# A change to a kernel

A Trainium2 kernel in raw Bass. Each change is traced through the code before it is run; then its result is given, and at the end why.

## The inputs

From the reference program:

~~~python
kernel_name = 'mk_macaron_d1_jaxref_r4_137a34'
_drawn_inputs = setup_inputs
def setup_inputs(seed: int=0):
    np.random.seed(seed)
    _w = jnp.asarray
    def _L0_attn_setup():
        import jax, jax.numpy as jnp
        import numpy as np
        B, N, C = (4, 1370, 256)
        H, DH = (16, C // 16)
        N_ROPE = 1369
        def _rotate_half(x):
            x1, x2 = jnp.split(x, 2, axis=-1)
            return jnp.concatenate([-x2, x1], axis=-1)
        def _rope_apply(x, sin, cos):
            return x * cos + _rotate_half(x) * sin
        key = jax.random.key(seed)
        ks = jax.random.split(key, 7)
        return {'x': jax.random.normal(ks[0], (B, N, C), dtype=jnp.float32), 'sin': jax.random.normal(ks[1], (N_ROPE, DH), dtype=jnp.float32), 'cos': jax.random.normal(ks[2], (N_ROPE, DH), dtype=jnp.float32), 'w_qkv': jax.random.normal(ks[3], (C, 3 * C), dtype=jnp.float32) * C ** (-0.5), 'b_qkv': jax.random.normal(ks[4], (3 * C,), dtype=jnp.float32) * 0.02, 'w_proj': jax.random.normal(ks[5], (C, C), dtype=jnp.float32) * C ** (-0.5), 'b_proj': jax.random.normal(ks[6], (C,), dtype=jnp.float32) * 0.02}
    _L0_attn_in = _L0_attn_setup()
    def _L0_ffn_setup():
        import jax, jax.numpy as jnp
        import numpy as np
        B, T, D, F_FF, E, TOP_K = (8, 512, 256, 1024, 8, 2)
        CAP_FACTOR = 1.25
        key = jax.random.key(seed)
        ks = jax.random.split(key, 7)
        s = 0.02
        return {'x': jax.random.normal(ks[0], (B, T, D), dtype=jnp.float32), 'w_router': jax.random.normal(ks[1], (D, E), dtype=jnp.float32) * s, 'b_router': jnp.zeros((E,), dtype=jnp.float32), 'w1': jax.random.normal(ks[2], (E, D, F_FF), dtype=jnp.float32) * s, 'b1': jnp.zeros((E, F_FF), dtype=jnp.float32), 'w2': jax.random.normal(ks[3], (E, F_FF, D), dtype=jnp.float32) * s, 'b2': jnp.zeros((E, D), dtype=jnp.float32)}
    _L0_ffn_in = _L0_ffn_setup()
    _d = {'L0_attn_x': _L0_attn_in['x'], 'L0_attn_sin': _L0_attn_in['sin'], 'L0_attn_cos': _L0_attn_in['cos'], 'L0_attn_w_qkv': _L0_attn_in['w_qkv'], 'L0_attn_b_qkv': _L0_attn_in['b_qkv'], 'L0_attn_w_proj': _L0_attn_in['w_proj'], 'L0_attn_b_proj': _L0_attn_in['b_proj'], 'L0_ffn_w_router': _L0_ffn_in['w_router'], 'L0_ffn_b_router': _L0_ffn_in['b_router'], 'L0_ffn_w1': _L0_ffn_in['w1'], 'L0_ffn_b1': _L0_ffn_in['b1'], 'L0_ffn_w2': _L0_ffn_in['w2'], 'L0_ffn_b2': _L0_ffn_in['b2']}
    _x0 = _d['L0_attn_x']
    _d['L0_attn_x'] = jax.random.normal(jax.random.fold_in(jax.random.key(seed), 1), (2, 2048, 256), dtype=_x0.dtype)
    del _x0
    return _d
def setup_inputs(seed=0):
    import zlib
    import numpy as np
    out = dict(_drawn_inputs(seed))
    spreads = {'L0_ffn_b_router': (0.0, 0.1), 'L0_ffn_b1': (0.0, 0.318), 'L0_ffn_b2': (0.0, 0.1)}
    factors = {}
    for name, (base, spread) in spreads.items():
        noise = np.random.default_rng([zlib.crc32(name.encode()), seed]).standard_normal(out[name].shape)
        drawn = base * np.exp(spread * noise) if base else spread * noise
        out[name] = jnp.asarray(drawn.astype(out[name].dtype))
    for name, factor in factors.items():
        out[name] = (out[name] * factor).astype(out[name].dtype)
    return out
~~~

## The kernel

This version passes the check below. Parts that the changes do not touch are left out, as marked.

~~~python
from contextlib import ExitStack
import concourse.bass as bass
from concourse import mybir
F32, F32R, BF16, I32 = mybir.dt.float32, mybir.dt.float32r, mybir.dt.bfloat16, mybir.dt.int32
ALU = mybir.AluOpType
ACT = mybir.ActivationFunctionType
AX = mybir.AxisListType
P = 128
B, T, D = 2, 2048, 256
N = B * T
KD = D // P
H, DH = 16, 16
HALF = DH // 2
N_ROPE = 1369
PREFIX = T - N_ROPE
NE, FF = 8, 1024
KF = FF // P
CAP = int(1.25 * N / NE)
SLOT_TILES = CAP // P
TILES = N // P
CHUNK = 512
CT = CHUNK // P
NCH = N // CHUNK
BCH = T // CHUNK
ROW = D + 2
SLOTS = NE * CAP
EPS = 1e-5
NH = B * H
KT = T // P
PARTS = 3
SPLIT = 6
# ... lines 32 to 37 stand in the diff
HH = CAP // 2
def wait(eng, sem, value):
    if not isinstance(value, int) or value > 0:
        eng.wait_ge(sem, value)
def hold(eng, sem, value, passed):
    if not isinstance(value, int) or value > 0:
        eng.wait_ge(sem, value)
        eng.sem_inc(passed, 1)
class Norm:
    pass
class Steps:
    def __init__(self, eng, sem):
        self.eng, self.sem, self.base, self.n = eng, sem, 0, 0
    def add(self, ins):
        ins.then_inc(self.sem, 1)
        self.n += 1
    def settle(self):
        self.eng.wait_ge(self.sem, self.base + self.n)
    def settle_alone(self, passed):
        hold(self.eng, self.sem, self.base + self.n, passed)
    def restart(self, base):
        self.base, self.n = base, 0
def pair_loop(eng, steps, head, body, pairs):
# ... lines 61 to 63 left out
    per = steps.n - at if steps else 0
# ... lines 65 to 71 left out
def build(nc, x, sin, cos, w_qkv, b_qkv, w_proj, b_proj, w_router, b_router, w1, b1, w2, b2, out):
    ctx = ExitStack()
    def sem(name):
        return ctx.enter_context(nc.semaphore(name))
    def pair(name):
        return [sem(f"{name}{q}") for q in range(2)]
    def sb(scope, name, shape, dt=F32):
        return scope.enter_context(nc.sbuf_tensor(name, shape, dt))
    def ps(scope, name, shape, dt=F32):
# ... lines 81 to 87 left out
    with ctx:
# ... lines 89 to 94 left out
        before = sb(ctx, "before", [P, P], BF16)
# ... lines 96 to 123 left out
        def setup(scope):
# ... lines 125 to 160 left out
            def tensor(pe):
                pe.wait_ge(consts, 1)
                pe.wait_ge(first_loaded, 48)
                nc.tensor.transpose(start.bank, b1_nat[:], ident[0:NE * KF, 0:NE * KF]).then_inc(b1_turned, 1)
                pe.wait_ge(b1_out, 1)
            def scalar(act):
# ... lines 167 to 172 left out
                nc.scalar.activation(b1T[:], start.bank, ACT.Copy).then_inc(b1_out, 1)
# ... lines 174 to 258 left out
        def norm_stats(nb, steps, c, q):
            for j in range(CT):
                ins = nc.vector.bn_stats(nb.st[q][:, j, :], nb.x[:, bass.ds(c * CT + j, 1), :].rearrange("p a d -> p (a d)"))
            steps.add(ins)
            steps.settle_alone(passed[0])
            for j in range(CT):
                ins = nc.vector.bn_aggr(nb.mv[q][:, j, :], nb.st[q][:, j, :])
            ins.then_inc(nb.stats, 1)
# ... lines 267 to 271 left out
        def norm_apply(dve, nb, c, q):
            wait(dve, nb.turned, c - 1)
            dve.wait_ge(nb.stats, c + 1)
            dve.wait_ge(nb.rstd, c + 1)
            for j in range(CT):
                ins = nc.vector.tensor_scalar(nb.xn[q][:, j, :], nb.x[:, bass.ds(c * CT + j, 1), :].rearrange("p a d -> p (a d)"),
                                              nb.mv[q][:, j, 0:1], nb.rs[q][:, j:j + 1], ALU.subtract, ALU.mult)
            ins.then_inc(nb.normed, 1)
        def norm_turn(pe, nb, c, q):
            pe.wait_ge(nb.normed, c + 1)
            wait(pe, nb.xT_ready, c)
            for k in range(KD):
                for j in range(CT):
                    ins = nc.tensor.transpose(nb.pT[:, k, j * P:(j + 1) * P], nb.xn[q][:, j, k * P:(k + 1) * P], ident[:])
            ins.then_inc(nb.turned, 1)
# ... lines 287 to 289 left out
        def load_sums(sp, i, q, num, rcp, o_loaded):
            b, qc = i // 2, 2 * (i % 2) + q
            for k in range(KD):
                h0 = b * H + k * HT
                src = attn[bass.ds(h0 * 32, HT * 32), bass.ds(qc * CHUNK, CHUNK)]
                sp.dma_start(num[q][:, k], src.rearrange("(h r) t -> h r t", r=32)[:, 0:DH, :]).then_inc(o_loaded[q], 16)
                src = rden[bass.ds(h0, HT), bass.ds(qc * CHUNK, CHUNK)]
                sp.dma_start(rcp[q][:, k], src.unsqueeze(1).to_broadcast([HT, DH, CHUNK])).then_inc(o_loaded[q], 16)
# ... lines 298 to 300 left out
        def route(m, project, XR, start=None, num=None, rcp=None, o_loaded=None):
            tag = f"r{m}"
            with ExitStack() as scope:
# ... lines 304 to 307 left out
                eq = [sb(scope, f"eq{tag}{q}", [P, 2, CT, NE]) for q in range(2)]
# ... lines 309 to 332 left out
                routed, scattered = sem(f"routed{tag}"), pair(f"scattered{tag}")
# ... lines 334 to 344 left out
                def _(sp):
                    if not project:
                        def load(c, q, n):
                            wait(sp, x_loaded[q], 16 * n)
                            sp.dma_start(XR[:, bass.ds(c * CT, CT), :],
                                         x[bass.ds(c * CHUNK, CHUNK), :].rearrange("(t p) d -> p t d", p=P)).then_inc(x_loaded[q], 16)
# ... lines 351 to 367 left out
                    def store(c):
                        sp.wait_ge(x_ready, c + 1)
                        sp.dma_start(resid[m][bass.ds(c * CHUNK, CHUNK), :].rearrange("(t p) d -> p t d", p=P),
                                     XR[:, bass.ds(c * CT, CT), :]).then_inc(x_stored, 16)
                        hold(sp, x_stored, 16 * (c + 1), passed[2])
# ... lines 373 to 386 left out
                def _(pe):
                    def attend(c, q):
                        pe.wait_ge(o_made, c + 1)
                        wait(pe, x_ready, c)
                        for j in range(CT):
                            for k in range(KD):
                                ins = nc.tensor.matmul(pY[:, j // 2, j % 2, :], onT[q][:, k, j * P:(j + 1) * P], wp[:, k, :],
                                                       start=(k == 0), stop=(k == KD - 1))
                            if j % 2:
                                ins.then_inc(projected, 1)
                    def score(c, q):
                        pe.wait_ge(nb.xT_ready, c + 1)
                        wait(pe, masked, c - 1)
                        for j in range(CT):
                            for k in range(KD):
                                ins = nc.tensor.matmul(pL[q][:, j, :], nb.xT[q][:, k, j * P:(j + 1) * P], wr[:, k, :],
# ... lines 403 to 420 left out
                    def body(i, last):
                        for q in range(2):
                            c = 2 * i + q
                            if project and not last:
                                attend(c + 2, q)
                            if not (last and q):
                                norm_turn(pe, nb, c + 1, 1 - q)
                            prefix(c, q)
                            if not (last and q):
                                score(c + 1, 1 - q)
                    pair_loop(pe, None, head, body, NCH // 2)
                @block.scalar
                def _(act):
                    def evacuate(c, q):
                        wait(act, logits, c - 1)
                        norm_evacuate(act, nb, c, q)
                    def body(i, last):
                        for q in range(2):
                            c = 2 * i + q
                            if not (last and q):
                                evacuate(c + 1, 1 - q)
                            act.wait_ge(less_made, c + 1)
                            nc.scalar.activation(ex[q][:], less[q][:], ACT.Exp).then_inc(exped, 1)
                            act.wait_ge(nb.normed, c + 1)
                            wait(act, scattered[q], 128 * i)
                            nc.scalar.activation(rows[q][:, :, :, 0:D], nb.xn[q][:].unsqueeze(1).to_broadcast([P, 2, CT, D]),
                                                 ACT.Copy).then_inc(row_copied, 1)
# ... lines 448 to 462 left out
                    def body(i, last):
                        for q in range(2):
                            if not last:
                                norm_rstd(pool, nb, 2 * i + q + 2, q)
                            scatter(2 * i + q, q)
# ... lines 468 to 478 left out
                def _(dve):
                    steps = Steps(dve, steps_sem)
                    def divide(c, q, n):
                        dve.wait_ge(o_loaded[q], 64 * (n + 1))
                        wait(dve, projected, 2 * (c - 1))
                        nc.vector.tensor_tensor(out=onT[q][:], in0=num[q], in1=rcp[q], op=ALU.mult).then_inc(o_made, 1)
                    def residual(c, q, n):
# ... lines 486 to 488 left out
                        for g in range(2):
                            dve.wait_ge(projected, 2 * c + g + 1)
                            xs = XR[:, bass.ds(c * CT + 2 * g, 2), :]
                            ins = nc.vector.tensor_tensor(out=xs, in0=pY[:, g], in1=xs, op=ALU.add)
                        ins.then_inc(x_ready, 1)
# ... lines 494 to 520 left out
                    def place(c, q, n):
# ... lines 522 to 544 left out
                        wait(dve, scattered[q], 128 * n)
# ... lines 546 to 557 left out
                    def normalise(c, q):
                        wait(dve, row_copied, c - 1)
# ... lines 560 to 574 left out
                    def body(i, last):
                        for q in range(2):
                            c = 2 * i + q
                            if project and not last:
                                divide(c + 2, q, i + 1)
                            if not (last and q):
                                normalise(c + 1, 1 - q)
                            choose(c, q)
                            if not last:
                                residual(c + 2, q, i + 1)
                                norm_stats(nb, steps, c + 2, q)
                            place(c, q, i)
                            if project and isinstance(i, int) and c == 0:
                                dve.wait_ge(den_loaded, 16)
                                nc.vector.reciprocal(den[:], den[:]).then_inc(den_inv, 1)
                    pair_loop(dve, steps, head, body, NCH // 2)
        def experts(m):
            tag = f"e{m}"
            with ExitStack() as scope:
# ... lines 594 to 608 left out
                x_in, x_turned, x_out = pair(f"x_in{tag}"), sem(f"x_turned{tag}"), sem(f"x_out{tag}")
# ... lines 610 to 618 left out
                NG = len(GROUPS)
# ... lines 620 to 627 left out
                    def body(i):
                        for q in range(2):
                            e = 2 * i + q + 2
                            sp.wait_ge(added, 16 * SLOT_TILES * (e - 1))
                            load_slots(e, q)
                            sp.wait_ge(o_out, SLOT_TILES * (e - 1))
                            load_weights(sp, e, q)
# ... lines 635 to 641 left out
                def _(pe):
                    def turn(e, q, n, g0, g1):
                        pe.wait_ge(x_in[q], 16 * (n + 1))
                        for g in range(g0, g1):
                            a, b = GROUPS[g]
                            wait(pe, x_out, NG * e + g - 1)
                            for j in range(a, b):
                                for k in range(KD):
                                    ins = nc.tensor.transpose(pX[:, (NG * q + g) % 2, k, (j - a) * P:(j - a + 1) * P],
                                                              XE[q][:, j, k * P:(k + 1) * P], ident[:])
                            ins.then_inc(x_turned, 1)
                    def up(e):
                        pe.wait_ge(w1_lo, e + 1)
                        pe.wait_ge(x_out, NG * (e + 1))
                        for f in range(KF):
                            wait(pe, g_made, KF * e + f - 1)
                            for h in range(2):
                                for k in range(KD):
                                    for n, (a, b) in enumerate(PASSES):
                                        ins = nc.tensor.matmul(pH[:, f % 2, h, 0:HH], W1s[a][:, k, f * P:(f + 1) * P],
                                                               XT[b][:, k, h * HH:(h + 1) * HH],
                                                               start=(k == 0 and n == 0), stop=(k == KD - 1 and n == 2))
                            ins.then_inc(h_made, 1)
                    def down(e, q, j0, j1):
                        pe.wait_ge(w2_lo, e + 1)
                        for j in range(j0, j1):
                            wait(pe, o_out, SLOT_TILES * e + j - 1)
                            for f in range(KF):
                                if j == 0:
                                    pe.wait_ge(h_out, KF * e + f + 1)
                                for n, (a, b) in enumerate(PASSES):
                                    ins = nc.tensor.matmul(pO[:, (SLOT_TILES * q + j) % 2, 0:D], hid[b][:, f, j * P:(j + 1) * P],
                                                           W2s[a][:, f, :], start=(f == 0 and n == 0), stop=(f == KF - 1 and n == 2))
                            ins.then_inc(o_made, 1)
                    def body(i, last):
                        for q in range(2):
                            e = 2 * i + q
                            up(e)
                            if not (last and q):
                                turn(e + 1, 1 - q, i + q, 0, 2)
                            down(e, q, 0, 1)
                            if not (last and q):
                                turn(e + 1, 1 - q, i + q, 2, NG)
                            down(e, q, 1, SLOT_TILES)
# ... lines 686 to 690 left out
                def _(act):
                    def high1(e, q, n):
                        act.wait_ge(w_loaded[q], 48 * (n + 1 + (NE // 2) * m))
                        wait(act, h_made, KF * e)
                        nc.scalar.activation(W1s[0][:], W1[q][:], ACT.Copy).then_inc(w1_hi, 1)
                    def body(i, last):
                        for q in range(2):
# ... lines 698 to 700 left out
                            for f in range(KF):
                                act.wait_ge(h_made, KF * e + f + 1)
                                wait(act, h_out, KF * e + f - HRING + 1)
                                nc.scalar.activation(hf[f % HRING][:].rearrange("p (h c) -> p h c", h=2), pH[:, f % 2, :, 0:HH],
                                                     ACT.Gelu, bias=b1c[q][:, f:f + 1]).then_inc(g_made, 1)
                                if f == 1:
                                    wait(act, o_made, SLOT_TILES * e)
# ... lines 708 to 714 left out
                def _(dve):
                    def evacuate(e, q):
                        for g, (a, b) in enumerate(GROUPS):
                            dve.wait_ge(x_turned, NG * e + g + 1)
                            wait(dve, h_made, KF * e)
# ... lines 720 to 745 left out
                    def body(i, last):
                        for q in range(2):
                            e = 2 * i + q
                            for f in range(KF):
                                hidden(e, f)
                            if not (last and q):
                                evacuate(e + 1, 1 - q)
                            wait(dve, added, 16 * SLOT_TILES * (e - 1))
                            for j in range(SLOT_TILES):
                                result(e, q, j)
                                if j == 0 and not (last and q):
                                    low1(e + 1, 1 - q)
# ... lines 758 to 761 left out
                def _(pool):
# ... lines 763 to 768 left out
                    def body(i, last):
                        for q in range(2):
                            e = 2 * i + q
                            low2(e, q)
                            wait(pool, added, 16 * SLOT_TILES * e)
                            for j in range(SLOT_TILES):
                                hold(pool, y_made, SLOT_TILES * e + j + 1, passed[1])
                                nc.gpsimd.indirect_dma_start(
                                    out=resid[m], out_offset=bass.IndirectOffsetOnAxis(ap=XE[q][:].bitcast(I32)[:, j, D + 1:D + 2], axis=0),
                                    in_=Y[q][:, j, :], in_offset=None, compute_op=ALU.add).then_inc(added, 16)
                    pair_loop(pool, None, lambda: None, body, NE // 2)
                    pool.wait_ge(added, 16 * SLOT_TILES * NE)
        def load_parts(sp, n, dq, dk, sm):
            for s in range(2):
                at = 0
                for part, copies in ((0, 3), (1, 2), (2, 1)):
                    rows = slice((s * SPLIT + at) * HALF, (s * SPLIT + at + copies) * HALF)
                    view = qk_parts.rearrange("(b w g a s h d) t -> w s b g h a d t", b=B, w=2, g=FT // 2, a=PARTS, s=2, h=HT)
                    at_head = (bass.ds(n // H, 1), bass.ds((n // HT) % 2, 1), bass.ds(n % HT, 1))
                    qs = view[(0, s) + at_head + (part,)].rearrange("b g h d t -> (b g h d) t")
                    ks = view[(1, s) + at_head + (slice(0, copies),)].rearrange("b g h a d t -> (b g h) a d t")
# ... lines 790 to 796 stand in the diff
                LAG = 2
                ta = [sb(scope, f"ta{r}", [P, CHUNK]) for r in range(2)]
                tb = [sb(scope, f"tb{r}", [P, CHUNK]) for r in range(2)]
                tr = [sb(scope, f"tr{r}", [P, CHUNK]) for r in range(RING)]
                rem = [sb(scope, f"rem{r}", [P, CHUNK]) for r in range(RING)]
                spl = [sb(scope, f"spl{r}", [P, PARTS, CHUNK], BF16) for r in range(RING)]
                pQ = ps(scope, "pQ", [P, 2, CHUNK])
                pV = ps(scope, "pV", [P, 2, 2, D])
                steps_sem = sem("dve_stepsq")
                x_loaded = pair("x_loadedq")
# ... lines 807 to 813 left out
                def _(sp):
                    def load(c, q, n):
                        wait(sp, x_loaded[q], 16 * n)
                        sp.dma_start(XR[:, bass.ds(c * CT, CT), :],
                                     resid[0][bass.ds(c * CHUNK, CHUNK), :].rearrange("(t p) d -> p t d", p=P)).then_inc(x_loaded[q], 16)
                    for q in range(2):
                        load(q, q, 0)
                    with sp.Fori(1, NCH // 2) as i:
                        for q in range(2):
                            load(2 * i + q, q, i)
                    def store(i, k0, k1):
                        for k in range(k0, k1):
                            q, f = divmod(k, FT)
                            sp.wait_ge(low, ITEMS * i + k + 1)
                            sp.wait_ge(mid, ITEMS * i + k + 1)
                            b, qc = i // 2, 2 * (i % 2) + q
                            base = (b * FT + f) * PARTS * P
                            dst = qk_parts[bass.ds(base, PARTS * P), bass.ds(qc * CHUNK, CHUNK)].rearrange("(a p) t -> p a t", a=PARTS)
                            sp.dma_start(dst, spl[k % RING][:]).then_inc(stored[k % RING], 16)
                    with sp.Fori(0, NCH // 2 - 1) as i:
# ... lines 834 to 840 stand in the diff
                @block.tensor
                def _(pe):
                    def turn(c, q):
                        norm_turn(pe, nb, c, q)
                    def body(i, last):
                        for q in range(2):
                            c = 2 * i + q
                            pe.wait_ge(nb.xT_ready, c + 1)
                            for f in range(FT):
                                if f == 3 and not (last and q):
                                    turn(c + 1, 1 - q)
                                wait(pe, q_read, FT * c + f - 1)
                                for k in range(KD):
                                    ins = nc.tensor.matmul(pQ[:, f % 2, :], wqk[:, k, f * P:(f + 1) * P], nb.xT[q][:, k, :],
                                                           start=(k == 0), stop=(k == KD - 1))
                                ins.then_inc(q_made, 1)
# ... lines 857 to 859 left out
                                wait(pe, v_out, 2 * c + g - 1)
                                for j in range(2):
                                    for k in range(KD):
                                        t = 2 * g + j
                                        ins = nc.tensor.matmul(pV[:, g, j, :], nb.xT[q][:, k, t * P:(t + 1) * P], wv[:, k, :],
# ... lines 865 to 876 stand in the diff
                    def evacuate(c, q):
                        wait(act, q_made, FT * (c - 1))
                        norm_evacuate(act, nb, c, q)
                    def high(n, r, uses):
                        act.wait_ge(summed, n + 1)
                        wait(act, stored[r], 16 * uses)
# ... lines 883 to 886 left out
                    def body(i, last):
                        for k in range(ITEMS):
                            n = ITEMS * i + k
                            if k % FT == 3 and not (last and k >= FT):
                                evacuate(2 * i + k // FT + 1, 1 - k // FT)
                            high(n, k % RING, 2 * i + k // RING)
                            if not (isinstance(i, int) and i == 0 and k < LAG):
                                middle(n - LAG, (k - LAG) % RING)
# ... lines 895 to 899 left out
                def _(pool):
                    def add(n, k):
                        pool.wait_ge(q_read, n + 1)
                        wait(pool, rem_made, n - RING + 1)
                        nc.gpsimd.tensor_tensor(out=tr[k % RING][:], in0=ta[k % 2][:], in1=tb[k % 2][:], op=ALU.add).then_inc(summed, 1)
# ... lines 905 to 907 left out
                    def body(i, last):
                        for k in range(ITEMS):
                            n = ITEMS * i + k
                            if k % FT == 0 and not (last and k >= FT):
                                norm_rstd(pool, nb, 2 * i + k // FT + 1, 1 - k // FT)
                            add(n, k)
                            if not (isinstance(i, int) and i == 0 and k < LAG + 1):
                                lowest(n - LAG - 1, (k - LAG - 1) % RING)
# ... lines 916 to 922 left out
                def _(dve):
# ... lines 924 to 927 left out
                    def rope(n, k, qc):
                        f = k % FT
                        dve.wait_ge(q_made, n + 1)
                        wait(dve, summed, n - 1)
# ... lines 932 to 935 left out
                        for a, b in ((0, 64), (64, 0)):
                            ins = nc.vector.scalar_tensor_tensor(out=tb[k % 2][a:a + 64, :], in0=pQ[b:b + 64, f % 2, :],
                                                                 scalar=bqk[b:b + 64, f:f + 1], in1=sn[b:b + 64, :],
                                                                 op0=ALU.add, op1=ALU.mult)
                        ins.then_inc(q_read, 1)
                    def remainder(n, r):
                        dve.wait_ge(hi, n + 1)
                        wait(dve, low, n - RING + 1)
# ... lines 944 to 948 left out
                    def body(i, last):
                        for k in range(ITEMS):
# ... lines 951 to 959 left out
                            if not (isinstance(i, int) and i == 0 and k < LAG):
                                remainder(n - LAG, (k - LAG) % RING)
                            if f in (1, 2):
                                g = f - 1
                                dve.wait_ge(v_made, 2 * c + g + 1)
                                nc.vector.tensor_tensor(out=VA[:, bass.ds(c * CT + 2 * g, 2), :], in0=pV[:, g],
# ... lines 966 to 969 left out
                    for s in range(4 * EARLY):
                        if s in (3, 6):
                            n = total - LAG + s // 3 - 1
                            remainder(n, n % RING)
                        t, j = divmod(s, 4)
                        dve.wait_ge(m_scored, s + 1)
# ... lines 976 to 987 stand in the diff
                mx4 = [mx40, sb(scope, "mx41", [P, KT, 4])]
                mx = sb(scope, "mx", [P, KT])
                ma = sb(scope, "ma", [P, 3, KT])
                mp = sb(scope, "mp", [P, PARTS, 32], BF16)
                mt = sb(scope, "mt", [P, PARTS, 32], BF16)
                oe = [sb(scope, f"oe{q}", [P, CHUNK]) for q in range(2)]
                den = sb(scope, "den0", [P, H * T // P])
                pS = ps(scope, "pS", [P, 2, 2, CHUNK])
                MB = 3
# ... lines 997 to 1003 stand in the diff
                scored, exped, summed, o_out = sem("scored"), sem("expeda"), sem("summeda"), sem("o_outa")
                v_ready, bias_added = sem("v_ready"), sem("bias_added")
                den_loaded, den_inv, den_stored = sem("den_loaded0"), sem("den_inv0"), sem("den_stored0")
                o_stored = pair("o_stored")
                block = scope.enter_context(nc.Block())
                HALFS = 2 * KT
                MS = 4 * KT
                def maxima_of(n, u):
                    return (n + 1, u + LEAD) if u + LEAD < KT else (n + 2, u + LEAD - KT)
                bank = [s % MB for s in range(MS - 1)] + [1]
                before_bank = [max(r for r in range(s - MS, s) if bank[r % MS] == bank[s]) + 1 for s in range(MS)]
# ... lines 1015 to 1072 stand in the diff
                    run(sp, body)
                    sp.wait_ge(den_stored, 16)
                    for q in range(2):
                        load_sums(sp, 0, q, num, rcp, o_loaded)
                    store(NH - 1, 1)
                    for q in range(2):
# ... lines 1079 to 1097 stand in the diff
                        if u == 0:
                            pe.wait_ge(v_ready, n + 1)
                            wait(pe, o_out, n)
                        for j in range(4):
                            ins = nc.tensor.matmul(pO[32 * j:32 * (j + 1), :], vh[q][:, u, :], pt[u % RING][:, j * CHUNK:(j + 1) * CHUNK],
                                                   start=(u == 0), stop=(u == KT - 1))
# ... lines 1104 to 1134 stand in the diff
                def _(act):
                    def evacuate(h, q, uses):
# ... lines 1137 to 1143 stand in the diff
                            wait(act, summed, KT * n + u - RING + 1)
                            for g in range(2):
                                act.wait_ge(scored, HALFS * n + 2 * u + g + 1)
                                nc.scalar.activation(pt[u % RING][:, g * 1024:(g + 1) * 1024], pS[:, g], ACT.Exp,
                                                     scale=DH ** -0.5).then_inc(exped, 1)
                            if u == 0 and not (isinstance(n, int) and n == 0):
                                evacuate(n - 1, 1 - q, (n - 1) // 2)
                    run(act, body)
                    evacuate(NH - 1, 1, NH // 2 - 1)
                @block.vector
                def _(dve):
                    def reduce(h, t, q, j0, j1):
                        for j in range(j0, j1):
                            s = 4 * t + j
                            dve.wait_ge(m_scored, MS * h + s + 1)
                            nc.vector.tensor_reduce(out=mx4[q][:, t, j:j + 1], in_=pM[:, bank[s], :], axis=AX.X,
                                                    op=ALU.max).then_inc(m_reduced, 1)
                    def finish(h, u, q):
                        if u == KT - LEAD:
                            dve.wait_ge(m_reduced, MS * (h + 1))
                            wait(dve, m_parted, h)
                            nc.vector.tensor_reduce(out=mx[:], in_=mx4[q][:], axis=AX.X, op=ALU.max).then_inc(m_done, 1)
                        if u == KT - LEAD + 1:
                            dve.wait_ge(m_parted, h + 1)
                            wait(dve, max_stored, 16 * h)
# ... lines 1169 to 1175 stand in the diff
                            if exists(h):
                                reduce(h, t, mqq, 0, 3)
                            if exists(n + 1):
                                finish(n + 1, u, 1 - q)
                            if exists(h):
                                reduce(h, t, mqq, 3, 4)
                        if isinstance(n, int) and n == NH - 3:
                            dve.wait_ge(den_loaded, 16)
                            nc.vector.reciprocal(den[:], den[:]).then_inc(den_inv, 1)
                    run(dve, body)
                @block.gpsimd
                def _(pool):
                    steps = Steps(pool, pool_steps)
                    def split_maxima(h):
# ... lines 1190 to 1192 left out
                        for a in range(2):
                            steps.settle_alone(passed[1])
                            steps.add(nc.gpsimd.tensor_copy(mp[:, a, 0:KT], ma[:, a]))
                            steps.settle()
# ... lines 1197 to 1210 stand in the diff
                            h0 = ((n + 1) % H) * DH
                            src = VA[:, bass.ds(b * KT, KT), bass.ds(h0, DH)]
                            nc.gpsimd.tensor_copy(vh[1 - q][:, :, 0:DH], src).then_inc(v_ready, 1)
                            split_maxima(n + 1)
                        if not (isinstance(n, int) and n < 0):
                            xs = XR[:, bass.ds(n, 1), :].rearrange("p a d -> p (a d)")
                            nc.gpsimd.tensor_tensor(out=xs, in0=xs, in1=bp[:], op=ALU.add).then_inc(bias_added, 1)
                    run(pool, body, steps)
                    pool.wait_ge(bias_added, TILES)
        with ExitStack() as scope:
            XR = sb(scope, "XR0", [P, TILES, D])
            route(0, False, XR, setup(scope))
        experts(0)
        with ExitStack() as scope:
            XR = sb(scope, "XR1", [P, TILES, D])
            num, rcp = ([t[:, q * KD * CHUNK:(q + 1) * KD * CHUNK].rearrange("p (k t) -> p k t", k=KD) for q in range(2)]
                        for t in (cosT, sinT))
# ... lines 1228 to 1239 stand in the diff
        "L0_ffn_w_router", "L0_ffn_b_router", "L0_ffn_w1", "L0_ffn_b1", "L0_ffn_w2", "L0_ffn_b2"]
def kernel(**inputs):
    import numpy as np
    import concourse.bacc as bacc
# ... lines 1244 to 1257 left out
~~~

## The check

Each version is built for the chip and then run in the instruction-level simulator with its race detector on. The run must end, and the outputs must be finite and agree with the reference within bounds. A version can fail by a data race, a semaphore race, a deadlock, NaN or inf, wrong values, a read of memory that it has not written, or a refusal by the build. The simulator fills memory that was never written with NaN and refuses most reads of bytes that still belong to an earlier tile.

## Change 1, to the kernel above

~~~diff
--- before.py
+++ after.py
@@ -32,6 +32,8 @@
 QROWS = SPLIT * DH
 MROWS = QROWS + PARTS
 LEAD = 5
+HEADS = 4
+LOADS = 12 * 16
 EARLY = 4
 FT = 4
 HT = P // DH
@@ -790,7 +792,7 @@
                     sp.dma_start(dq[rows, :], qs.unsqueeze(0).to_broadcast([copies, HALF, T])).then_inc(sm, 16)
                     sp.dma_start(dk[rows, :], ks[0]).then_inc(sm, 16)
                     at += copies
-        def qkv(VA, XR, mq0, mk0, mx40, m_loaded, m_scored, m_reduced):
+        def qkv(VA, XR, hq0, hk0, mx40, hd_loaded, m_scored, m_reduced):
             with ExitStack() as scope:
                 nb = norm_buffers(scope, "q", XR)
                 RING = 4
@@ -834,7 +836,7 @@
                         store(i, 0, ITEMS)
                     for r in range(RING):
                         sp.wait_ge(stored[r], 16 * (ITEMS // RING) * (NCH // 2 - 1))
-                    load_parts(sp, 0, mq0, mk0, m_loaded[0])
+                    load_parts(sp, 0, hq0, hk0, hd_loaded[0])
                     store(NCH // 2 - 1, 0, ITEMS)
                     for r in range(RING):
                         sp.wait_ge(stored[r], 16 * (ITEMS // RING) * (NCH // 2))
@@ -865,12 +867,12 @@
                                                                start=(k == 0), stop=(k == KD - 1))
                                 ins.then_inc(v_made, 1)
                     pair_loop(pe, None, lambda: turn(0, 0), body, NCH // 2)
-                    pe.wait_ge(m_loaded[0], 192)
+                    pe.wait_ge(hd_loaded[0], LOADS)
                     pe.wait_ge(q_read, ITEMS * (NCH // 2))
                     for s in range(4 * EARLY):
                         t, j = divmod(s, 4)
                         wait(pe, m_reduced, s - 1)
-                        nc.tensor.matmul(pQ[:, s % 2, :], mq0[:, t * P:(t + 1) * P], mk0[:, j * CHUNK:(j + 1) * CHUNK],
+                        nc.tensor.matmul(pQ[:, s % 2, :], hq0[0:QROWS, t * P:(t + 1) * P], hk0[0:QROWS, j * CHUNK:(j + 1) * CHUNK],
                                          start=True, stop=True).then_inc(m_scored, 1)
                 @block.scalar
                 def _(act):
@@ -976,12 +978,10 @@
                         nc.vector.tensor_reduce(out=mx40[:, t, j:j + 1], in_=pQ[:, s % 2, :], axis=AX.X,
                                                 op=ALU.max).then_inc(m_reduced, 1)
                     dve.wait_ge(m_reduced, 4 * EARLY)
-        def attention(VA, XR, mq0, mk0, mx40, m_loaded, m_scored, m_reduced, num, rcp, o_loaded):
+        def attention(VA, XR, hq0, hk0, mx40, hd_loaded, m_scored, m_reduced, num, rcp, o_loaded):
             with ExitStack() as scope:
-                mq = [mq0, sb(scope, "mq1", [QROWS, T], BF16)]
-                mk = [mk0, sb(scope, "mk1", [QROWS, T], BF16)]
-                eq = [sb(scope, f"eq{q}", [MROWS, T], BF16) for q in range(2)]
-                ek = [sb(scope, f"ek{q}", [MROWS, T], BF16) for q in range(2)]
+                hq = [hq0] + [sb(scope, f"hq{r}", [MROWS, T], BF16) for r in range(1, HEADS)]
+                hk = [hk0] + [sb(scope, f"hk{r}", [MROWS, T], BF16) for r in range(1, HEADS)]
                 RING = 4
                 pt = [sb(scope, f"pt{r}", [P, T]) for r in range(RING)]
                 vh = [sb(scope, f"vh{q}", [P, KT, 32]) for q in range(2)]
@@ -997,7 +997,7 @@
                 pM = ps(scope, "pM", [P, MB, CHUNK])
                 pO = ps(scope, "pOv", [P, CHUNK])
                 inited = sem("inited")
-                e_loaded, m_rows = pair("e_loaded"), pair("m_rows")
+                m_rows = pair("m_rows")
                 max_stored = sem("max_stored")
                 m_done = sem("m_done")
                 pool_steps, m_parted, m_turned = sem("pool_stepsa"), sem("m_parted"), sem("m_turned")
@@ -1015,58 +1015,56 @@
                 def exists(h):
                     return not isinstance(h, int) or h < NH
                 def run(eng, body, steps=None):
-                    body(-1, 1)
+                    body(-1, HEADS - 1)
                     if steps:
                         per0 = steps.n
                     body(0, 0)
                     if steps:
                         per = steps.n - per0
-                    body(1, 1)
-                    with eng.Fori(1, NH // 2 - 2) as i:
-                        for q in range(2):
+                    for n in range(1, HEADS):
+                        body(n, n)
+                    with eng.Fori(1, NH // HEADS - 1) as i:
+                        for r in range(HEADS):
                             if steps:
-                                steps.restart(per0 + (2 * i + q) * per)
-                            body(2 * i + q, q)
-                    for n in range(NH - 4, NH):
+                                steps.restart(per0 + (HEADS * i + r) * per)
+                            body(HEADS * i + r, r)
+                    for n in range(NH - HEADS, NH):
                         if steps:
                             steps.restart(per0 + n * per)
-                        body(n, n % 2)
+                        body(n, n % HEADS)
                 @block.sync
                 def _(sp):
-                    def max_to_rows(h, q):
+                    def max_to_rows(h, r):
+                        q = r % 2
                         sp.wait_ge(m_turned, h + 1)
                         sp.dma_start(max_rows[q], mt[:].rearrange("p a i -> p (a i)")).then_inc(max_stored, 16)
                         sp.wait_ge(max_stored, 16 * (h + 1))
                         src = max_rows[q].rearrange("(b j) (a i) -> a j b i", b=4, a=PARTS)[:, 0:KT]
                         for a in range(PARTS):
-                            sp.dma_start(eq[q][QROWS + a:QROWS + a + 1, :].rearrange("o (j b i) -> o j b i", j=KT, b=4),
+                            sp.dma_start(hq[r][QROWS + a:QROWS + a + 1, :].rearrange("o (j b i) -> o j b i", j=KT, b=4),
                                          src[a:a + 1]).then_inc(m_rows[q], 16)
-                    def body(n, q):
-                        first = isinstance(n, int) and n < 0
-                        if first:
-                            load_parts(sp, 1, mq[1], mk[1], m_loaded[1])
-                            load_parts(sp, 0, eq[0], ek[0], e_loaded[0])
+                    def body(n, r):
+                        q = r % 2
+                        if isinstance(n, int) and n < 0:
+                            for h in (1, 2):
+                                load_parts(sp, h, hq[h], hk[h], hd_loaded[h])
                             for e in range(NE):
                                 sp.dma_start(slots[e * CAP:(e + 1) * CAP, D:D + 2].rearrange("(p j) d -> p j d", p=P),
                                              meta[:]).then_inc(slots_ready, 16)
-                        else:
-                            if exists(n + 1):
-                                wait(sp, scored, HALFS * n)
-                                load_parts(sp, n + 1, eq[1 - q], ek[1 - q], e_loaded[1 - q])
-                            if not (isinstance(n, int) and n == 0):
-                                store(n - 1, 1 - q)
+                        elif exists(n + 3):
+                            wait(sp, scored, HALFS * n)
+                            load_parts(sp, n + 3, hq[(r + 3) % HEADS], hk[(r + 3) % HEADS], hd_loaded[(r + 3) % HEADS])
+                        if not (isinstance(n, int) and n <= 0):
+                            store(n - 1, 1 - q)
                         if isinstance(n, int) and n == NH - 4:
-                            for r in range(2):
-                                sp.wait_ge(o_stored[r], 16 * H // 2)
+                            for parity in range(2):
+                                sp.wait_ge(o_stored[parity], 16 * H // 2)
                             sp.dma_start(den[:], denominators(0)).then_inc(den_loaded, 16)
                         if isinstance(n, int) and n == NH - 2:
                             sp.wait_ge(den_inv, 1)
                             sp.dma_start(reciprocals(0), den[:]).then_inc(den_stored, 16)
                         if exists(n + 1):
-                            max_to_rows(n + 1, 1 - q)
-                            if exists(n + 3):
-                                sp.wait_ge(m_reduced, MS * (n + 2))
-                                load_parts(sp, n + 3, mq[1 - q], mk[1 - q], m_loaded[1 - q])
+                            max_to_rows(n + 1, (r + 1) % HEADS)
                     def store(h, q):
                         sp.wait_ge(o_out, h + 1)
                         sp.dma_start(attn[bass.ds(h * 32, 32), :].rearrange("r (j t) -> j r t", j=4), oe[q][:]).then_inc(o_stored[q], 16)
@@ -1079,19 +1077,21 @@
                         sp.wait_ge(o_stored[q], 16 * NH // 2)
                 @block.tensor
                 def _(pe):
-                    def maxima(h, t, q, j0, j1):
+                    def loaded(h, r):
+                        pe.wait_ge(hd_loaded[r], LOADS * (h // HEADS + 1))
+                    def maxima(h, t, r, j0, j1):
                         if t == 0 and j0 == 0:
-                            pe.wait_ge(m_loaded[q], 192 * ((h - q) // 2 + 1 if isinstance(h, int) else h // 2 + 1))
+                            loaded(h, r)
                         for j in range(j0, j1):
                             s = 4 * t + j
                             wait(pe, m_reduced, MS * h + before_bank[s])
-                            nc.tensor.matmul(pM[:, bank[s], :], mq[q][:, t * P:(t + 1) * P], mk[q][:, j * CHUNK:(j + 1) * CHUNK],
+                            nc.tensor.matmul(pM[:, bank[s], :], hq[r][0:QROWS, t * P:(t + 1) * P], hk[r][0:QROWS, j * CHUNK:(j + 1) * CHUNK],
                                              start=True, stop=True).then_inc(m_scored, 1)
-                    def scores(n, u, g, q):
+                    def scores(n, u, g, r):
                         wait(pe, exped, HALFS * n + 2 * u + g - 1)
                         for j in range(2):
-                            ins = nc.tensor.matmul(pS[:, g, j, :], ek[q][:, u * P:(u + 1) * P],
-                                                   eq[q][:, (2 * g + j) * CHUNK:(2 * g + j + 1) * CHUNK], start=True, stop=True)
+                            ins = nc.tensor.matmul(pS[:, g, j, :], hk[r][:, u * P:(u + 1) * P],
+                                                   hq[r][:, (2 * g + j) * CHUNK:(2 * g + j + 1) * CHUNK], start=True, stop=True)
                         ins.then_inc(scored, 1)
                     def values(n, u, q):
                         pe.wait_ge(exped, HALFS * n + 2 * u + 2)
@@ -1104,31 +1104,31 @@
                         ins.then_inc(summed, 1)
                     for t in range(EARLY, LEAD):
                         maxima(0, t, 0, 0, 4)
-                    def body(n, q):
+                    def body(n, r):
+                        q = r % 2
                         real = not (isinstance(n, int) and n < 0)
                         for u in range(KT):
                             h, t = maxima_of(n, u)
-                            mqq = 1 - q if t >= LEAD else q
+                            mr = (r + (1 if t >= LEAD else 2)) % HEADS
                             if real:
                                 if u == 0:
-                                    half = n // 2
                                     if isinstance(n, int) and n == 0:
                                         pe.wait_ge(inited, 1)
-                                    pe.wait_ge(e_loaded[q], 192 * (half + 1))
-                                    pe.wait_ge(m_rows[q], 48 * (half + 1))
-                                scores(n, u, 0, q)
+                                    loaded(n, r)
+                                    pe.wait_ge(m_rows[q], 48 * (n // 2 + 1))
+                                scores(n, u, 0, r)
                             if exists(h):
-                                maxima(h, t, mqq, 0, 2)
+                                maxima(h, t, mr, 0, 2)
                             if real:
-                                scores(n, u, 1, q)
+                                scores(n, u, 1, r)
                             if exists(h):
-                                maxima(h, t, mqq, 2, 3)
+                                maxima(h, t, mr, 2, 3)
                             if real and u:
                                 values(n, u - 1, q)
                             elif real and not (isinstance(n, int) and n == 0):
                                 values(n - 1, KT - 1, 1 - q)
                             if exists(h):
-                                maxima(h, t, mqq, 3, 4)
+                                maxima(h, t, mr, 3, 4)
                     run(pe, body)
                     values(NH - 1, KT - 1, 1)
                 @block.scalar
@@ -1137,7 +1137,8 @@
                         act.wait_ge(summed, KT * (h + 1))
                         wait(act, o_stored[q], 16 * uses)
                         nc.scalar.activation(oe[q][:], pO[:], ACT.Copy).then_inc(o_out, 1)
-                    def body(n, q):
+                    def body(n, r):
+                        q = r % 2
                         if isinstance(n, int) and n < 0:
                             return
                         for u in range(KT):
@@ -1169,7 +1170,8 @@
                             nc.vector.transpose(mt[:], mp[:]).then_inc(m_turned, 1)
                     for t in range(EARLY, LEAD):
                         reduce(0, t, 0, 0, 4)
-                    def body(n, q):
+                    def body(n, r):
+                        q = r % 2
                         for u in range(KT):
                             h, t = maxima_of(n, u)
                             mqq = 1 - q if t >= LEAD else q
@@ -1197,14 +1199,16 @@
                             steps.add(nc.gpsimd.tensor_tensor(out=ma[:, a + 1], in0=ma[:, a], in1=mp[:, a, 0:KT], op=ALU.subtract))
                         steps.settle_alone(passed[1])
                         nc.gpsimd.tensor_copy(mp[:, 2, 0:KT], ma[:, 2]).then_inc(m_parted, 1)
+                    for r in range(HEADS):
+                        steps.add(nc.gpsimd.memset(hk[r][QROWS:MROWS, :], 1.0))
+                        steps.settle()
                     for q in range(2):
-                        steps.add(nc.gpsimd.memset(ek[q][QROWS:MROWS, :], 1.0))
-                        steps.settle()
                         steps.add(nc.gpsimd.memset(vh[q][:], 1.0))
                         steps.settle()
                     nc.gpsimd.memset(mp[:], 0.0).then_inc(inited, 1)
                     pool.wait_ge(inited, 1)
-                    def body(n, q):
+                    def body(n, r):
+                        q = r % 2
                         if exists(n + 1):
                             hold(pool, summed, KT * n, passed[1])
                             b = (n + 1) // H
@@ -1228,12 +1232,13 @@
             o_loaded = pair("o_loaded")
             with ExitStack() as inner:
                 VA = sb(inner, "VA", [P, TILES, D])
-                mq0 = sb(inner, "mq0", [QROWS, T], BF16)
-                mk0 = sb(inner, "mk0", [QROWS, T], BF16)
+                hq0 = sb(inner, "hq0", [MROWS, T], BF16)
+                hk0 = sb(inner, "hk0", [MROWS, T], BF16)
                 mx40 = sb(inner, "mx40", [P, KT, 4])
-                m_loaded, m_scored, m_reduced = pair("m_loaded"), sem("m_scored"), sem("m_reduced")
-                qkv(VA, XR, mq0, mk0, mx40, m_loaded, m_scored, m_reduced)
-                attention(VA, XR, mq0, mk0, mx40, m_loaded, m_scored, m_reduced, num, rcp, o_loaded)
+                hd_loaded = [sem(f"hd_loaded{r}") for r in range(HEADS)]
+                m_scored, m_reduced = sem("m_scored"), sem("m_reduced")
+                qkv(VA, XR, hq0, hk0, mx40, hd_loaded, m_scored, m_reduced)
+                attention(VA, XR, hq0, hk0, mx40, hd_loaded, m_scored, m_reduced, num, rcp, o_loaded)
             route(1, True, XR, None, num, rcp, o_loaded)
         experts(1)
 _INS = ["L0_attn_x", "L0_attn_sin", "L0_attn_cos", "L0_attn_w_qkv", "L0_attn_b_qkv", "L0_attn_w_proj", "L0_attn_b_proj",
~~~

### Trace

1. Hunks in order.
 - Constants: `HEADS = 4`, `LOADS = 12 * 16`.
 - `qkv`: `mq0/mk0/m_loaded` become `hq0/hk0/hd_loaded`; the early maxima matmuls slice `[0:QROWS]`.
 - `attention`: `mq`, `mk`, `eq`, `ek` (two each) become rings `hq`, `hk` of four `[MROWS, T]` BF16 tiles; `e_loaded` goes.
 - `run`: prologue heads -1 to 3, a loop of four bodies per trip, a tail of four heads; bodies take `r`, with `q = r % 2`.
 - SP: one load per head, three heads ahead; the `m_reduced` wait and the second load go; the `scored` wait moves under `exists(n + 3)`.
 - PE: helper `loaded`, ring index `mr`, a wait on `hd_loaded`.
 - ACT, DVE, Pool: `q` derived from `r`; Pool memsets four `hk` row groups.
 - Caller: `hq0`, `hk0` with MROWS rows, four semaphores.

2. Sizes. QROWS = 6·16 = 96 and MROWS = 99. There were eight tiles of T·2 = 4096 bytes per partition, and there are eight now; the pair outside the inner scopes stays a pair. Row count does not change the bytes per partition. Semaphores: four removed (`m_loaded` pair, `e_loaded` pair), four added. Space is unchanged.

3. Does `LOADS` match `load_parts`? Two values of s, three parts, two DMAs each give 12 DMAs of 16, so 192. The rows end at (6 + 6)·8 = 96, inside the 99 rows. The constant is right.

4. Trips of `run`, with NH = 32. Prologue: `body(-1, 3)`, `body(0, 0)`, then 1, 2, 3. `Fori(1, 7)` gives i = 1..6, hence n = 4..27. The tail is 28..31 with r = 0..3. Each head occurs once and r = n mod 4, with -1 mapped to 3. Parity `q = r % 2` is 1 for n = -1, as before.

5. Ring index on PE. At n = -1, u = 0 gives h = 0, t = 5, and `mr` = (3+1)%4 = 0. At u = 11, h = 1, t = 0 and `mr` = (3+2)%4 = 1. At n = 5, u = 11: h = 7, `mr` = (1+2)%4 = 3. At n = 29, u = 11: h = 31, `mr` = 3. At n = 30, u = 11, h = 32 and `exists` stops it. All match h mod 4.

6. Who loads each head before its first read? Head 0 is loaded in `qkv`, and PE there waits `hd_loaded[0], LOADS`; that covers the tile t = 4 issued in `attention` without a wait, since PE has already passed it. Heads 1 and 2 load in SP body -1. Head 3 loads in body 0, where `wait(sp, scored, 0)` emits nothing and the slot is new. Head n+3 loads in body n; its first read is in PE body n+1 at u = 11, behind `loaded(h, r)`. For n = 4: head 7, `LOADS * (7 // 4 + 1)` = 384, the second load of slot 3. For head 31: 192·8 = 1536, and slot 3 gets heads 3, 7, ..., 31, eight loads. With h symbolic, `h // HEADS` divides an expression just as the old `h // 2` did.

7. Could a load overwrite a slot still in use? Body n writes slot (r+3)%4, which held head n-1. SP waits `scored >= HALFS * n`, and the scores of head n-1 end at exactly HALFS·n. Its maxima were issued earlier on PE, and the Trainium skill's TensorE page says matmuls start and complete in program order. The scores of that head also waited for `m_rows`, which follows from all its reductions. So the removed `m_reduced` wait is covered by the stronger `scored` one. At n = 1 the load of head 4 into slot 0 waits for HALFS, head 0's last score.

8. Does a later load satisfy an earlier wait? Head h+4 shares `hd_loaded[r]` with head h, but it is issued only after head h has been scored, so both PE waits for head h have been passed. No foreign increments meet them.

9. `max_to_rows(n+1, (r+1)%4)` writes rows 96 to 98 of a slot. The last reader was the scores of head n-3, finished under the same `scored` wait. The concurrent maxima read rows 0 to 95 only, by `hq[r][0:QROWS, ...]`, so bytes are disjoint. The DRAM buffer `max_rows[q]` alternates by parity: head n+1 overwrites what head n-1's three DMAs read. Head n-1 scored implies its `m_rows` wait passed, which closes this while `exists(n + 3)` holds.

10. Suspicion: at n = 29 and 30 the `scored` wait is gone. Which line then orders `max_rows[q]`, the slot rows and `m_rows[q]`? `store(n - 1, 1 - q)` comes first and does `sp.wait_ge(o_out, h + 1)`: at n = 29, `o_out >= 29`. ACT raises that after `summed >= KT * 29`, so head 28 was exponentiated and therefore scored. For head 30 the parity predecessor is 28, as needed. At n = 30, `o_out >= 30` covers head 29 before head 31. The moved wait leaves no hole there.

11. Unwritten rows. Scores read all 99 rows of both operands. `hq` rows 96 to 98 come from `max_to_rows`, guarded by `m_rows[q] >= 48 * (n // 2 + 1)`. `hk` rows 96 to 98 come from the Pool loop over all four r, settled before `inited`, which PE awaits at n = 0. Later loads touch rows 0 to 95 only, so the ones persist. Starting partition 96 is the same legal start as for the old `ek`.

12. Pool's `Steps` count: the start adds 4 + 2 = 6 where it was 4, but `per0 = steps.n` is taken after `body(-1, ...)`. Heads 1 to 3 continue the count, and `restart(per0 + (HEADS * i + r) * per)` at i = 1, r = 0 gives per0 + 4·per, exactly where body 3 ended. The tail uses per0 + n·per.

13. Cycles? SP body n waits scores through n-1, then o_out for n-1 (produced in ACT body n at u = 0), then `m_turned` for n+1 (DVE in body n, near u = 12). From n = 0 on, PE body n needs only loads from SP body n-1 or before and rows from body n-1. ACT's `evacuate` of n-1 needs the store of n-3, done in SP body n-2. No cycle forms. `store` still runs once for each of heads 0 to 30 in bodies 1 to 31, plus the final `store(NH - 1, 1)`; the den wait at n = 28 finds heads 0 to 15 already issued.

14. Values: `eq` held the same split rows as `mq`, so sharing one tile changes no operand data, and K = 96 against K = 99 is chosen by the slices.

15. Forecast: no fault found. The riskiest access is the reload of slot (r+3)%4 without the old `m_reduced` wait, closed by `wait(sp, scored, HALFS * n)`; next is the tail without that wait, closed by `store`'s `o_out` wait. The version is expected to pass.

Verdict before the run: it passes the check (chance of passing: 90 in 100).

### Result

The version passed the check.

## Why change 1 passed

A near version deadlocked:

~~~text
DeadlockException: Deadlock detected!
simulate(): machine quiescent with 19 timeline(s) still parked — deadlock:
  core 0 I-11798: parked on SemWait { wait: SyncWait { sync_type: semaphore, id: 198, ant_name: Some("scored"), wait_mode: sem_ge_imm, wait_value: Some(929), wait_reg: None }, receive_overhead_ns: 8 }
  core 0 I-13946: parked on SemWait { wait: SyncWait { sync_type: semaphore, id: 166, ant_name: Some("m_scored"), wait_mode: sem_ge_imm, wait_value: Some(1941), wait_reg: None }, receive_overhead_ns: 7 }
[cut]
~~~

From that version to this one:

~~~diff
--- before.py
+++ after.py
@@ -1058,6 +1058,6 @@
                             store(n - 1, 1 - q)
                         if isinstance(n, int) and n == NH - 4:
-                            for r in range(2):
-                                sp.wait_ge(o_stored[r], 16 * H // 2)
+                            for parity in range(2):
+                                sp.wait_ge(o_stored[parity], 16 * H // 2)
                             sp.dma_start(den[:], denominators(0)).then_inc(den_loaded, 16)
                         if isinstance(n, int) and n == NH - 2:
~~~

The easiest place to break is SP's `body(n, r)` at `n == NH - 4` = 28. Its parameter is now named `r`, and the last line of that body uses it again: `max_to_rows(n + 1, (r + 1) % HEADS)`. A Python loop variable stays bound after the loop. The kernel before the change could write `for r in range(2)` there because its parameter was `q`. This version keeps `r` at 0 through `for parity in range(2)`, so head 29 goes to `hq[1]` and `m_rows[1]`.

In the near version the loop leaves `r` = 1. Head 29's rows then go to `hq[2]` and increment `m_rows[0]`. PE's wait for head 29 is `m_rows[1] >= 48 * (29 // 2 + 1)` = 720. Odd heads 1 to 27 supply only 14·48 = 672.

The message fits. `scored` 929 is 32·29 + 1, head 29's first scores. `m_scored` 1941 is 64·30 + 21, the first product of head 30 at t = 5, which PE issues in body 29 after those scores. PE's own wait lies in the cut part, so its place is likely, from these two numbers. The rule comes from the code and Python scoping.

On a chip. No chip run of this version is shown, and a pass in the simulator leaves that open.

The trace in hindsight. The forecast was right. Steps 7, 9 and 10 carried it: they show that `wait(sp, scored, HALFS * n)` covers the removed `m_reduced` wait and that, from n = 29, where the `scored` wait itself is gone, `store`'s `o_out` wait covers it. There is an omission: step 13 visits the den wait at n = 28 but never asks whether `r` keeps its value up to `max_to_rows`, and steps 4 and 5 check the index only on entry to a body and on PE. The near version failed at that unvisited place. The result settles, for the simulator, the doubts over slot reuse, the unit rows and cycles.

To carry over. When a change renames a Python function's parameter, check every inner loop in that function for the same name and every later use of it, above all in branches that run for one trip only.
